# A change to a kernel

A Trainium2 kernel in raw Bass. Each change is traced through the code before it is run; then its result is given, and at the end why.

## The inputs

From the reference program:

~~~python
kernel_name = 'mk_hybrid_d1_jaxref_r8_9868c2'
~~~

The reference program's inputs, by name, type and shape:

~~~text
L0_attn_a_x: float32 [2, 1024, 128]
L0_attn_a_W_query: float32 [128, 128]
L0_attn_a_W_key: float32 [128, 128]
L0_attn_a_W_value: float32 [128, 128]
L0_attn_a_W_proj: float32 [128, 128]
L0_attn_a_b_proj: float32 [128]
L0_attn_b_in_proj_w: float32 [384, 128]
L0_attn_b_in_proj_b: float32 [384]
L0_attn_b_out_w: float32 [128, 128]
L0_attn_b_out_b: float32 [128]
L0_ffn_Wr: float32 [8, 128]
L0_ffn_br: float32 [8]
L0_ffn_Wl1: float32 [8, 128, 512]
L0_ffn_bl1: float32 [8, 512]
L0_ffn_Wl2: float32 [8, 256, 128]
L0_ffn_bl2: float32 [8, 128]
L0_ffn_biases_N: float32 [8]
~~~

## The kernel

This version passes the check below. Parts that the changes do not touch are left out, as marked.

~~~python
from contextlib import ExitStack
import concourse.bass as bass
from concourse import mybir
F32 = mybir.dt.float32
BF16 = mybir.dt.bfloat16
F32R = mybir.dt.float32r
ALU = mybir.AluOpType
ACT = mybir.ActivationFunctionType
AX = mybir.AxisListType
P = 128
BATCH, TOKENS, DIM = 2, 1024, 128
ROLL = 32
TILES = TOKENS // P
QUADS = BATCH * 2
QT = 4
QCOLS = QT * P
EPS = 1e-5
A_HEADS, A_DIM = 16, 8
GROUP = 4
GROUPS = A_HEADS // GROUP
UNITS = BATCH * GROUPS
PARTS = 3
PAIR_ROWS = PARTS * PARTS * A_DIM
MAX_ROWS_FROM = PAIR_ROWS + PARTS
SCORE_ROWS = MAX_ROWS_FROM + PARTS
VCOLS = A_DIM + 1
A_SCALE = float(A_DIM) ** -0.5
EXPERTS, HID = 8, 256
B_HEADS, B_DIM, WIN = 8, 16, 64
B_PAIRS = B_HEADS // 2
WINS_PER_QUAD = QCOLS // WIN
B_SCALE = float(B_DIM) ** -0.5
NEG_BIG = -1e30
NEG_HUGE = -3e38
STEPS = []
for _c in range(2):
    for _j in range(4 * _c + 4):
        _q = max(P * _j, QCOLS * _c)
        STEPS.append((_c, _j, _q, QCOLS * (_c + 1) - _q))
N_STEPS = len(STEPS)
DIAG = [s for s, (c, j, q, w) in enumerate(STEPS) if q == P * j]
LAST_STEP = [3, N_STEPS - 1]
ROUNDS = []
for _i in range(TILES):
    for _h in range(GROUP):
        for _kc in range(1 + (_i >= QT)):
            ROUNDS.append((_i, _h, _kc, min(QCOLS, P * (_i + 1) - QCOLS * _kc)))
N_ROUNDS = len(ROUNDS)
HALF_ROUNDS = QT * GROUP
RING = 3
AHEAD = 3
def stage_plan():
    plan = [("S1", r) for r in range(AHEAD)] + [("CTX_PREV", 1), ("MAX", 1)]
    work = sum(w for _, _, _, w in ROUNDS) / sum(GROUP * w for _, _, _, w in STEPS)
    r, done1, done2 = AHEAD, sum(ROUNDS[r][3] for r in range(AHEAD)), 0
    maxed = False
    def rounds_until(goal):
        nonlocal r, done1
        while r < N_ROUNDS and done1 < goal:
            plan.append(("S1", r))
            done1 += ROUNDS[r][3]
            r += 1
    for s in range(N_STEPS):
        for half in range(2):
            plan.append(("S2", 2 * s + half))
            done2 += 2 * STEPS[s][3]
            if half and s >= 1:
                plan.append(("PV", s - 1))
                if s - 1 == LAST_STEP[0]:
                    plan.append(("CTX_COPY", 0))
                if s - 1 == LAST_STEP[0] + 1:
                    plan.append(("CTX", 0))
            rounds_until(done2 * work)
        if not maxed and r >= HALF_ROUNDS + RING and s >= 7:
            plan.append(("MAX_NEXT", 0))
            maxed = True
    rounds_until(1 << 30)
    plan += [("PV", N_STEPS - 1), ("CTX_COPY", 1)]
    return plan
PLAN = stage_plan()
EARLY = {2: "NORM", 6: "TURN", 8: "ROUTER", 12: "ROUTER_EXP", 19: "WEIGHTS"}
ITEMS = [(n, f) for n in range(EXPERTS) for f in range(2)]
TURN_AT = 4
X_LOW_AT = 5
ROUTE_AT = 6
ROUTE_EXP_AT = 8
WEIGHTS_AT = 14
DOWN_LAG = 3
FINISH_AT = (1, 3, 5, 7)
Y_TURN_AT = DOWN_LAG + 1
Y_ADD_AT = Y_TURN_AT + 1
K_ACT, K_DVE, K_POOL = range(0, 4), range(4, 6), range(6, 8)
FIRST_QK_AT, FIRST_K_AT, FIRST_V_AT = 8, 9, 14
def b_plan():
    plan = []
    pairs = QUADS * QT
    for t in range(pairs + 5):
        c, j = t // QT + 1, t % QT
        if t < pairs:
            plan.append(("S", t))
        for kind, lag in (("T", 2), ("O", 4), ("W", 3), ("Y", 5)):
            if 0 <= t - lag < pairs:
                plan.append((kind, t - lag))
        if t < pairs:
            plan.append(("E", t))
        if t >= 5 and (t - 5) % QT == QT - 1:
            plan.append(("ADD", (t - 5) // QT))
        if c < QUADS:
            plan += [[("STEPS", 2 * QUADS + c)], [("NORM", 2 * QUADS + c)], [("QK", c), ("K_MASK", 2 * c)],
                     [("K_MASK", 2 * c + 1), ("V", c)]][j]
        plan += {13: [("STEPS", 3 * QUADS)], 14: [("NORM", 3 * QUADS)], 15: [("ROUTER", 0)],
                 17: [("ROUTER_EXP", 0)], 20: [("WEIGHTS", 0)]}.get(t, [])
    return plan
B_PLAN = b_plan()
class Chain:
    def __init__(self, eng, sem):
        self.eng, self.sem, self.n = eng, sem, 0
    def add(self, ins):
        self.n += 1
        return ins.then_inc(self.sem, 1)
    def settle(self):
        if self.n:
            self.eng.wait_ge(self.sem, self.n)
def build(nc, x, w_q, w_k, w_v, w_proj, b_proj, b_in_wt, b_in_b, b_in_b_t, b_out_wt, b_out_b,
          wr_t, br, wl1, bl1_t, wl2, bl2, biases, ident, ident_bf, causal, key_rows,
          expert_rows, head_mask, order, out):
    with ExitStack() as ctx:
        def sb(name, shape, dt=F32):
            return ctx.enter_context(nc.sbuf_tensor(name, shape, dt))
        def sem(name):
            return ctx.enter_context(nc.semaphore(name))
        q_dram = nc.dram_tensor("q_parts", [BATCH, 2, A_HEADS, 2 * PARTS - 1, A_DIM, QCOLS], BF16).ap()
        k_dram = nc.dram_tensor("k_parts", [BATCH, A_HEADS, PARTS, A_DIM, TOKENS], BF16).ap()
        xs = sb("x_rolled", [P, BATCH * TILES, DIM])
        xn = sb("x_normed", [P, QT, DIM])
        xn_t = sb("x_normed_t", [P, BATCH, TOKENS + ROLL])
        ident_s = sb("ident_s", [P, P])
        ident_b = sb("ident_b", [P, P], BF16)
        causal_s = sb("causal_s", [P, P], BF16)
        wa = sb("attn_a_weights", [P, 4, DIM])
        bproj_s = sb("bproj_s", [P, DIM])
        stats = sb("stats", [P, QT, 6])
        mv = sb("mean_var", [P, QT, 2])
        var_eps = sb("var_eps", [P, QT])
        minus_half = sb("minus_half", [P, QT])
        rstd = sb("rstd", [P, QT])
        v_s = sb("v_ones", [P, BATCH * TILES, A_HEADS, VCOLS])
        neg_max = sb("neg_max", [P, 2, GROUP, TILES])
        max_joined = sb("max_joined", [P, GROUP, QT])
        max_rest = sb("max_rest", [P, GROUP, QT])
        max_parts = sb("max_parts", [P, PARTS, GROUP, QT], BF16)
        max_t = sb("max_t", [PARTS * GROUP * QT, P], BF16)
        ctx_s = sb("ctx_s", [P, QCOLS])
        ctx_rec = sb("ctx_rec", [P, QT, GROUP])
# ... lines 155 to 164 left out
        with ExitStack() as early:
            region = early.enter_context(nc.sbuf_tensor("stacked_q_k", [P, BATCH, A_HEADS * TOKENS], F32))
            probs = early.enter_context(nc.sbuf_tensor("probs", [P, 2, GROUP, QCOLS], F32))
            scratch = early.enter_context(nc.sbuf_tensor("scratch", [P, 8, QCOLS], F32))
# ... lines 169 to 177 left out
        before = nc.sbuf_bytes_remaining
# ... lines 179 to 215 left out
        ps = ctx.enter_context(nc.psum_tensor("ps", [P, 8, QCOLS], F32))
        MISC = 7
# ... lines 218 to 283 left out
        s_y_t = sem("y_transposed")
        s_added = sem("y_added")
        s_bqk = sem("b_qk_done")
        s_bq_c = sem("b_q_copied")
# ... lines 288 to 304 left out
        def rolled(dram, b):
            full = TILES - 1
            yield (xs[:, b * TILES:b * TILES + full, :],
                   dram[b, ROLL:ROLL + full * P, :].rearrange("(t p) d -> p t d", p=P))
            yield xs[0:P - ROLL, b * TILES + full, :], dram[b, ROLL + full * P:TOKENS, :]
            yield xs[P - ROLL:P, b * TILES + full, :], dram[b, 0:ROLL, :]
        def quad_cols(c):
            return c // 2, ROLL + (c % 2) * QCOLS
        def b_banks(c):
            return (MISC, 6) if c == 0 else (0, 1)
        def norm_bank(g):
            return 0 if g in (QUADS, 3 * QUADS) else MISC
# ... lines 317 to 340 left out
        def norm_dve(dve, chain, g):
            for _ in norm_steps(dve, chain, g):
                pass
        def norm_pool(pool, g):
            pool.wait_ge(s_var, g + 1)
            if g:
                pool.wait_ge(s_normed, QT * g)
            nc.gpsimd.tensor_tensor(rstd[:], var_eps[:], minus_half[:], ALU.pow).then_inc(s_std, 1)
        def norm_pe(pe, g, bank=MISC):
            pe.wait_ge(s_normed, QT * (g + 1))
            for t in range(QT):
                ins = nc.tensor.transpose(ps[:, bank, t * P:(t + 1) * P], xn[:, t, :], ident_s[:])
            ins.then_inc(s_norm_t, 1)
        def norm_copy(act, g, r=None, bank=MISC):
            b, col = quad_cols(g % QUADS)
            act.wait_ge(s_norm_t, g + 1)
            if r is not None:
                if r >= 2:
                    act.wait_ge(s_up, 2 * len(ITEMS) * (r - 1))
                nc.scalar.copy(xh[:, r % 2, :], ps[:, bank, :]).then_inc(s_xh, 1)
            nc.scalar.copy(xn_t[:, b, col:col + QCOLS], ps[:, bank, :]).then_inc(s_xt, 1)
            if g < QUADS and g % 2:
                nc.scalar.copy(xn_t[:, b, 0:ROLL], ps[:, MISC, QCOLS - ROLL:QCOLS]).then_inc(s_xt, 1)
        PARTS_OUT = 2 * 16 * (3 * PARTS - 1)
        def xt_count(g):
            return g + 1 + (2 if g >= 3 else 1 if g >= 1 else 0)
# ... lines 367 to 383 left out
        def load_w2(sp):
            sp.wait_ge(s_wlo, 4)
            for f in range(2):
                sp.dma_start(scratch[:, 0:4, :].rearrange("p a (n f d) -> p (a n) f d", n=2, f=2)[:, :, f, :],
                             wl2[:, f * P:(f + 1) * P, :].rearrange("n h d -> h n d")).then_inc(s_w2, 16)
        W_PIECES = EXPERTS + EXPERTS // 2
        def w_piece(m):
            if m < EXPERTS:
                return scratch[:, m, :], w1_hi[:, m, :], w1_lo[:, m, :]
            e = slice(2 * (m - EXPERTS), 2 * (m - EXPERTS) + 2)
            raw = scratch[:, m - EXPERTS, :].rearrange("p (n f d) -> p n f d", n=2, f=2)
            return raw, w2_hi[:, e], w2_lo[:, e]
        def w_piece_at(u, sh):
            s, half = divmod(sh, 2)
            plain = [t for t in range(N_STEPS) if t not in DIAG]
            if u > GROUPS and half and s in plain:
                m = (u - GROUPS - 1) * len(plain) + plain.index(s)
                return m if m < W_PIECES else None
            return None
        @block.sync
        def _(sp):
# ... lines 405 to 438 left out
            for n in range(2 * UNITS):
# ... lines 440 to 446 left out
                sp.dma_start(q_rows[b][MAX_ROWS_FROM:SCORE_ROWS, half, hg * GROUP:(hg + 1) * GROUP, :]
                             .rearrange("r h (t q) -> r (h t) q", q=P), max_t[:]).then_inc(s_maxd, 16)
            sp.wait_ge(s_added, 3 * QUADS)
            for b in range(BATCH):
                for src, dst in rolled(out, b):
                    sp.dma_start(dst, src).then_inc(s_out, 16)
            sp.wait_ge(s_out, 96)
        W_ALL = 16 * 13
        @block.gpsimd
        def _(pool):
# ... lines 457 to 488 left out
            def mask_of(u, s):
                d = len(DIAG) * u + DIAG.index(s)
                pool.wait_ge(s_probs, GROUP * (N_STEPS * u + s + 1))
                tile = probs[:, s % 2, :, 0:P]
                nc.gpsimd.affine_select(out=tile, in_=tile, compare_op=ALU.is_ge, fill=0.0, base=0,
                                        pattern=[[0, GROUP], [1, P]], channel_multiplier=-1).then_inc(s_masked, 1)
            max_parts_of(0, 0)
            for u in range(UNITS):
                for kind, n in PLAN:
                    if kind == "S2" and n % 2 and n // 2 in DIAG:
                        mask_of(u, n // 2)
                    if kind == "S2" and u == UNITS - 1 and EARLY.get(n) == "NORM":
                        norm_pool(pool, QUADS)
                    if kind == "S2" and w_piece_at(u, n) is not None:
# ... lines 503 to 510 left out
            def b_k_mask(c, heads):
                pool.wait_ge(s_bk1, c + 1)
                if c >= 2:
                    pool.wait_ge(s_bs, QT * (c - 1))
                for h in heads:
                    nc.gpsimd.tensor_scalar(bk_s[:, c % 2, h, :], bk1_s, mask_s[:, h:h + 1], None, ALU.mult)\
                        .then_inc(s_bkp, 1)
            def expert_items(f_index, items):
                for i in items:
                    if f_index == QUADS - 1 and i - FIRST_K_AT - 2 in (0, 2):
                        b_k_mask(0, [K_POOL[(i - FIRST_K_AT - 2) // 2]])
                    k = len(ITEMS) * f_index + i
                    pool.wait_ge(s_gate, k + 1)
                    pool.wait_ge(s_wide_c, k // 2 + 1)
                    if k >= 2:
                        pool.wait_ge(s_lo, k - 1)
                    nc.gpsimd.tensor_tensor(hidden[:, k % 2, :], gated[:, k % 2, :], ew_wide[:, (k // 2) % 2, :],
                                            ALU.mult).then_inc(s_hid, 1)
# ... lines 529 to 536 left out
            def moe(g0, r0):
                for c in range(QUADS):
                    expert_items(r0 + c, (0, 1))
                    if c + 1 < QUADS or g0 == QUADS:
                        norm_pool(pool, g0 + c + 1)
                    expert_items(r0 + c, range(2, len(ITEMS)))
            moe(QUADS, 0)
            for kind, n in B_PLAN:
                if kind == "STEPS":
                    norm_pool(pool, n)
                if kind == "K_MASK" and n % 2 == 0:
                    b_k_mask(n // 2, K_POOL)
            moe(3 * QUADS, QUADS)
        @block.scalar
        def _(act):
            def parts_act(n):
                act.wait_ge(s_qk_psum, n + 1)
                if n >= 4:
                    act.wait_ge(s_parts_out, PARTS_OUT)
                p = part_s[:, n % 2, n // 2 % 2]
                nc.scalar.copy(p[:, 0, :], ps[:, n % 2, :]).then_inc(s_part1, 1)
            def parts_act2(n):
                act.wait_ge(s_rest, n + 1)
                nc.scalar.copy(part_s[:, n % 2, n // 2 % 2, 1, :], rest_s[:, n % 2, :]).then_inc(s_part2, 1)
            def v_act(c):
                act.wait_ge(s_v_psum, c + 1)
                nc.scalar.copy(v_s[:, c * QT:(c + 1) * QT, :, 0:A_DIM],
                               ps[:, 2 + c % 2, :].rearrange("p (t h d) -> p t h d", t=QT, h=A_HEADS)).then_inc(s_v, 1)
# ... lines 565 to 573 left out
            def max_copy(u, half):
                n = 2 * u + half
                act.wait_ge(s_maxt, n + 1)
                if n:
                    act.wait_ge(s_maxd, 16 * n)
                nc.scalar.copy(max_t[:], max_bank(ps)).then_inc(s_maxc, 1)
            def exps(u, sh):
                s, half = divmod(sh, 2)
                c, j, q, w = STEPS[s]
                k = N_STEPS * u + s
                if k >= 2 and half == 0:
                    act.wait_ge(s_pv, k - 1)
                for h in (2 * half, 2 * half + 1):
                    n = GROUP * k + h
                    act.wait_ge(s_s2, n + 1)
                    nc.scalar.activation(probs[:, s % 2, h, 0:w], ps[:, RING + n % RING, 0:w], ACT.Exp,
                                         scale=A_SCALE).then_inc(s_probs, 1)
            def ctx_copy(u, half):
                n = 2 * u + half
                act.wait_ge(s_pv, N_STEPS * u + LAST_STEP[half] + 1)
                if n:
                    act.wait_ge(s_ctx_t, n)
                nc.scalar.copy(ctx_s[:], ps[:, 6, :]).then_inc(s_ctx_copied, 1)
            def ctx_finish(b, halves=(0, 1)):
                for k in halves:
                    act.wait_ge(s_ctxf_t, 2 * b + k + 1)
                    if b and k == 0:
                        act.wait_ge(s_proj, 2)
                    bank = k if b == 0 else 6
                    nc.scalar.copy(ctx_t[:, k * QCOLS:(k + 1) * QCOLS], ps[:, bank, :]).then_inc(s_ctxf, 1)
                    if k == 0:
                        nc.scalar.copy(ctx_t[:, TOKENS:TOKENS + ROLL], ps[:, bank, 0:ROLL]).then_inc(s_ctxf, 1)
            def router_exp(g, r):
                act.wait_ge(s_rshift, r + 1)
                nc.scalar.activation(r_s[5], r_s[4], ACT.Exp).then_inc(s_rexp, 1)
            def ew_copy(r, banks=(MISC, MISC - 1)):
                act.wait_ge(s_ew_t, r + 1)
                nc.scalar.copy(ew_rows[0:PARTS * EXPERTS, r % 2, :], ew_bank(ps, banks[0])).then_inc(s_ew_c, 1)
                nc.scalar.copy(ew_t[0:EXPERTS, r % 2, :], ps[0:EXPERTS, banks[1], :]).then_inc(s_ew_c, 1)
            max_copy(0, 0)
            for u in range(UNITS):
                for kind, n in PLAN:
                    if kind == "S2":
                        exps(u, n)
                        m = w_piece_at(u, n)
                        if m is not None:
# ... lines 620 to 624 left out
                            nc.scalar.copy(hi, raw).then_inc(s_whi, 1)
                        early = EARLY.get(n) if u == UNITS - 1 else None
                        if early == "TURN":
                            norm_copy(act, QUADS, 0, 0)
                        if early == "ROUTER_EXP":
                            router_exp(QUADS, 0)
                        if early == "WEIGHTS":
                            ew_copy(0, (0, 1))
                    if kind == "MAX":
# ... lines 634 to 640 left out
            def b_q_copy(c):
                act.wait_ge(s_bqk, 2 * c + 1)
                if c >= 2:
                    act.wait_ge(s_bs, QT * (c - 1))
                nc.scalar.activation(bq_s[:, c % 2, :], ps[:, b_banks(c)[0], :], ACT.Identity, bias=b_bin[:, 0:1])\
                    .then_inc(s_bq_c, 1)
            def b_k_copy(c):
                act.wait_ge(s_bqk, 2 * c + 2)
                if c:
                    act.wait_ge(s_bkp, len(K_POOL) * c)
                    act.wait_ge(s_bkd, len(K_DVE) * c)
                nc.scalar.activation(bk1_s, ps[:, b_banks(c)[1], :], ACT.Identity, bias=b_bin[:, 1:2]).then_inc(s_bk1, 1)
            def b_k_mask(c, heads):
                for h in heads:
                    nc.scalar.activation(bk_s[:, c % 2, h, :], ps[:, b_banks(c)[1], :], ACT.Identity,
                                         bias=mask_bias[:, h:h + 1], scale=mask_s[:, h:h + 1]).then_inc(s_bk_c, 1)
            def high(k):
                act.wait_ge(s_hid, k + 1)
                if k >= 3:
                    act.wait_ge(s_down, k - 2)
                nc.scalar.copy(hid_hi[:, k % 3, :], hidden[:, k % 2, :]).then_inc(s_hi, 1)
            def expert_items(f, pieces):
                for i, (n, half) in enumerate(ITEMS):
# ... lines 664 to 675 left out
                    nc.scalar.activation(silu_s[:, k % 2, :], ps[:, 2 * (k % 2), :], ACT.Silu,
                                         bias=bl1_s[:, n, half:half + 1]).then_inc(s_silu, 1)
                    if i or f % QUADS:
                        high(k - 1)
                    if i in pieces:
                        pieces[i]()
            def y_copy(f):
                act.wait_ge(s_down, len(ITEMS) * (f + 1))
                if f:
                    act.wait_ge(s_y_t, f)
                nc.scalar.copy(y_s, ps[:, 5, :]).then_inc(s_y_c, 1)
            def moe(g0, r0):
                for c in range(QUADS):
                    pieces = {}
                    if c + 1 < QUADS:
                        pieces = {TURN_AT: lambda c=c: norm_copy(act, g0 + c + 1, r0 + c + 1),
                                  ROUTE_EXP_AT: lambda c=c: router_exp(g0 + c + 1, r0 + c + 1),
                                  WEIGHTS_AT: lambda c=c: ew_copy(r0 + c + 1)}
                    elif g0 == QUADS:
                        pieces = {TURN_AT: lambda: norm_copy(act, 2 * QUADS), FIRST_QK_AT: lambda: b_q_copy(0),
                                  FIRST_K_AT: lambda: b_k_copy(0)}
                        for h in K_ACT:
                            pieces[FIRST_K_AT + 1 + h] = lambda h=h: b_k_mask(0, [h])
                    if r0 + c == 0:
                        pieces[FINISH_AT[0]] = lambda: ctx_finish(1, (0,))
                        pieces[FINISH_AT[1]] = lambda: ctx_finish(1, (1,))
                    expert_items(r0 + c, pieces)
                high(len(ITEMS) * (r0 + QUADS) - 1)
                y_copy(r0 + QUADS - 1)
            act.wait_ge(s_late, 1)
            moe(QUADS, 0)
            def b_exp(p):
                act.wait_ge(s_bshift, p + 1)
                nc.scalar.activation(b_p[:, p % 3], b_p[:, p % 3], ACT.Exp, scale=B_SCALE).then_inc(s_bexp, 1)
            def b_pt_copy(p):
                act.wait_ge(s_bpt, p + 1)
                if p >= 2:
                    act.wait_ge(s_bo, p - 1)
                nc.scalar.copy(b_pt[:, p % 2], ps[:, 4, :].rearrange("p (g q) -> p g q", g=B_PAIRS)).then_inc(s_bpt_c, 1)
            def b_ot_copy(p):
                act.wait_ge(s_bot, p + 1)
                if p >= 2:
                    act.wait_ge(s_by, p - 1)
                nc.scalar.copy(b_ot[:, p % 2, :], ps[:, MISC, 0:P]).then_inc(s_bot_c, 1)
            for kind, n in B_PLAN:
                if kind == "NORM":
                    norm_copy(act, n, QUADS if n == 3 * QUADS else None, norm_bank(n))
                if kind == "QK":
                    b_q_copy(n)
                    b_k_copy(n)
                if kind == "K_MASK":
                    b_k_mask(n // 2, K_ACT[2 * (n % 2):2 * (n % 2) + 2])
                if kind == "E":
# ... lines 729 to 731 left out
                if kind == "O":
                    b_ot_copy(n)
                if kind == "ROUTER_EXP":
                    router_exp(3 * QUADS, QUADS)
                if kind == "WEIGHTS":
                    ew_copy(QUADS, (0, 1))
            moe(3 * QUADS, QUADS)
        @block.vector
        def _(dve):
# ... lines 741 to 751 left out
            def row_max(u, r):
                i, h, kc, w = ROUNDS[r]
                n = N_ROUNDS * u + r
                dve.wait_ge(s_s1, n + 1)
                if u and r == 0:
                    dve.wait_ge(s_maxp, 2 * u)
                nc.vector.tensor_reduce(neg_max[:, kc, h, i:i + 1], ps[:, n % RING, 0:w], AX.X, ALU.max,
                                        negate=True).then_inc(s_s1_read, 1)
                if r == N_ROUNDS - 1:
                    dve.wait_ge(s_s1_read, n + 1)
                    nc.vector.tensor_tensor(max_joined[:], neg_max[:, 0, :, QT:TILES], neg_max[:, 1, :, QT:TILES],
                                            ALU.min).then_inc(s_joined, 1)
# ... lines 764 to 779 left out
            def project(b, halves=(0, 1)):
                for k in halves:
                    c = 2 * b + k
                    dve.wait_ge(s_proj, c + 1)
                    x4 = xs[:, c * QT:(c + 1) * QT, :]
                    chain.settle()
                    nc.vector.tensor_tensor(x4, ps[:, k + 1 if b == 0 else 6, :].rearrange("p (t d) -> p t d", t=QT), x4, ALU.add)\
                        .then_inc(s_proj_read, 1)
                    dve.wait_ge(s_proj_read, c + 1)
                    chain.add(nc.vector.tensor_tensor(x4, x4, bproj_s[:].unsqueeze(1).to_broadcast([P, QT, DIM]), ALU.add))
            def x_low_steps(g, r):
                b, col = quad_cols(g % QUADS)
                dve.wait_ge(s_xt, xt_count(g))
                dve.wait_ge(s_xh, r + 1)
                if r >= 2:
                    dve.wait_ge(s_up, 2 * len(ITEMS) * (r - 1))
                nc.vector.tensor_tensor(xl[:, r % 2, :], xn_t[:, b, col:col + QCOLS], xh[:, r % 2, :].bitcast(F32),
                                        ALU.subtract).then_inc(s_xl, 1)
                yield
# ... lines 799 to 890 left out
            def route(g, r, bank=MISC):
                for _ in route_steps(g, r, bank):
                    pass
            for r in range(N_ROUNDS):
                row_max(0, r)
            for u in range(UNITS):
                for kind, n in PLAN:
# ... lines 898 to 901 left out
                    if kind == "CTX_PREV" and u % GROUPS:
                        ctx_norm(u - 1, 1)
                    early = EARLY.get(n) if kind == "S2" and u == UNITS - 1 else None
                    if early == "NORM":
                        norm_dve(dve, chain, QUADS)
                    if early == "ROUTER":
                        dve.wait_ge(s_w, W_ALL)
                        for _ in x_low_steps(QUADS, 0):
# ... lines 910 to 915 left out
            def low(k):
                dve.wait_ge(s_hi, k + 1)
                if k >= 3:
                    dve.wait_ge(s_down, k - 2)
                nc.vector.tensor_tensor(hid_lo[:, k % 3, :], hidden[:, k % 2, :], hid_hi[:, k % 3, :].bitcast(F32),
                                        ALU.subtract).then_inc(s_lo, 1)
            def b_v(c):
                for k in range(2):
                    dve.wait_ge(s_bv, 2 * c + k + 1)
                    if c >= 2:
                        dve.wait_ge(s_bo, QT * (c - 1))
                    for e in range(2):
                        lanes = slice(WIN * e, WIN * (e + 1))
                        src = ps[lanes, b_banks(c)[k], :].rearrange("p (w g e d) -> p w g e d", w=4, g=B_PAIRS, e=2)[:, :, :, e, :]
                        bias = b_bv[lanes, :].rearrange("p (g e d) -> p g e d", g=B_PAIRS, e=2)[:, :, e, :]
                        for w in range(4):
                            nc.vector.tensor_tensor(b_vbd[lanes, c % 2, 4 * k + w, :, e * B_DIM:(e + 1) * B_DIM],
                                                    src[:, w], bias, ALU.add).then_inc(s_bv_c, 1)
            def b_k_mask(c, heads):
                dve.wait_ge(s_bk1, c + 1)
                if c >= 2:
                    dve.wait_ge(s_bs, QT * (c - 1))
                for h in heads:
                    nc.vector.tensor_scalar(bk_s[:, c % 2, h, :], bk1_s, mask_s[:, h:h + 1], None, ALU.mult)\
                        .then_inc(s_bkd, 1)
            def expert_items(f, between):
                def take(i):
                    for steps, first, count in between:
                        if i >= first:
                            for _ in range(count):
                                if next(steps, "end") == "end":
                                    break
                for i, (n, half) in enumerate(ITEMS):
# ... lines 949 to 953 left out
                    nc.vector.scalar_tensor_tensor(out=gated[:, k % 2, :], in0=ps[:, 2 * (k % 2) + 1, :],
                                                   scalar=bl1_s[:, n, 2 + half:3 + half], in1=silu_s[:, k % 2, :],
                                                   op0=ALU.add, op1=ALU.mult).then_inc(s_gate, 1)
                    take(i)
                    if i or f % QUADS:
                        low(k - 1)
                        take(i)
                    if i == Y_ADD_AT and f % QUADS:
                        y_add(f - 1)
                    if f == 0 and i in FINISH_AT[2:]:
                        project(1, (FINISH_AT.index(i) - 2,))
                    if f == QUADS - 1 and i - FIRST_K_AT - 1 in range(len(K_DVE)):
                        b_k_mask(0, [K_DVE[i - FIRST_K_AT - 1]])
                    if f == QUADS - 1 and i == FIRST_V_AT + 1:
                        b_v(0)
                for steps, _, _ in between:
                    for _ in steps:
                        pass
            def y_add(f):
                dve.wait_ge(s_y_t, f + 1)
                x4 = xs[:, (f % QUADS) * QT:(f % QUADS + 1) * QT, :]
                chain.settle()
                nc.vector.tensor_tensor(x4, ps[:, 6, :].rearrange("p (t d) -> p t d", t=QT), x4, ALU.add)\
                    .then_inc(s_added, 1)
                dve.wait_ge(s_added, f + 1 + (QUADS if f >= QUADS else 0))
            def moe(g0, r0):
                for c in range(QUADS):
                    between = []
                    if c + 1 < QUADS:
                        between = [(norm_steps(dve, chain, g0 + c + 1), 0, 2),
                                   (x_low_steps(g0 + c + 1, r0 + c + 1), X_LOW_AT, 1),
                                   (route_steps(g0 + c + 1, r0 + c + 1), ROUTE_AT, 2)]
                    elif g0 == QUADS:
                        between = [(norm_steps(dve, chain, 2 * QUADS), 0, 2)]
                    expert_items(r0 + c, between)
                low(len(ITEMS) * (r0 + QUADS) - 1)
                y_add(r0 + QUADS - 1)
            dve.wait_ge(s_late, 1)
            moe(QUADS, 0)
            def b_shift(p, take):
                dve.wait_ge(s_bs, p + 1)
                s = ps[:, 2 + p % 2, :].rearrange("p (h k) -> p h k", h=B_HEADS)
                if p >= 3:
                    dve.wait_ge(s_bpt, p - 2)
                chain.add(nc.vector.tensor_reduce(b_mx[:, p % 2], s, AX.X, ALU.max))
                max_at = chain.n
                take(1)
                dve.wait_ge(s_dve, max_at)
                nc.vector.tensor_tensor(b_p[:, p % 3], s, b_mx[:, p % 2].unsqueeze(2).to_broadcast([P, B_HEADS, WIN]),
                                        ALU.subtract).then_inc(s_bshift, 1)
            def b_sums(p, take):
                dve.wait_ge(s_bexp, p + 1)
                if p >= 4:
                    dve.wait_ge(s_bo_n, p - 3)
                chain.add(nc.vector.tensor_reduce(b_sum[:, p % 4], b_p[:, p % 3], AX.X, ALU.add))
                sum_at = chain.n
                take(2)
                dve.wait_ge(s_dve, sum_at)
                chain.add(nc.vector.reciprocal(b_rec[:, p % 4], b_sum[:, p % 4]))
                rec_at[p] = chain.n
            rec_at = {}
            def b_norm(p):
                dve.wait_ge(s_bo, p + 1)
                dve.wait_ge(s_dve, rec_at[p])
                if p >= 2:
                    dve.wait_ge(s_bot, p - 1)
                nc.vector.tensor_tensor(b_o[:, p % 2, :].rearrange("p (h d) -> p h d", h=B_HEADS),
                                        ps[:, 6, 0:DIM].rearrange("p (h d) -> p h d", h=B_HEADS),
                                        b_rec[:, p % 4].unsqueeze(2).to_broadcast([P, B_HEADS, B_DIM]),
                                        ALU.mult).then_inc(s_bo_n, 1)
            def b_add(c):
                dve.wait_ge(s_by, QT * (c + 1))
                x4 = xs[:, c * QT:(c + 1) * QT, :]
                chain.settle()
                chain.add(nc.vector.scalar_tensor_tensor(out=x4, in0=ps[:, 5, :].rearrange("p (t d) -> p t d", t=QT),
                                                         scalar=2.0, in1=x4, op0=ALU.mult, op1=ALU.add))
                chain.settle()
                nc.vector.tensor_tensor(x4, x4, b_bout.unsqueeze(1).to_broadcast([P, QT, DIM]), ALU.add)\
                    .then_inc(s_added, 1)
                dve.wait_ge(s_added, QUADS + c + 1)
            steps = iter(())
            def take(count):
                for _ in range(count):
                    next(steps, None)
            for kind, n in B_PLAN:
                if kind == "STEPS":
                    steps = norm_steps(dve, chain, n)
                if kind in ("NORM", "WEIGHTS"):
                    for _ in steps:
                        pass
                if kind == "ROUTER":
                    for _ in x_low_steps(3 * QUADS, QUADS):
                        pass
                    steps = route_steps(3 * QUADS, QUADS, 0)
                if kind == "V":
                    b_v(n)
                if kind == "K_MASK" and n % 2 == 0:
                    b_k_mask(n // 2, K_DVE)
                if kind == "S":
                    b_shift(n, take)
                    if n:
                        b_sums(n - 1, take)
                if kind == "T" and n == QUADS * QT - 2:
                    b_sums(n + 1, take)
                if kind == "W":
                    b_norm(n)
                    take(2)
                if kind == "ADD":
                    b_add(n)
            moe(3 * QUADS, QUADS)
        @block.tensor
        def _(pe):
            pe.wait_ge(s_const, 48)
            pe.wait_ge(s_wa, 80)
            pe.wait_ge(s_ctx_clear, 1)
            for b in range(BATCH):
                for g in (2 * b, 2 * b + 1):
                    if g:
                        pe.wait_ge(s_xt, xt_count(g - 1))
                    norm_pe(pe, g)
                pe.wait_ge(s_xt, xt_count(2 * b + 1))
                for k in range(2):
                    cols = xn_t[:, b, k * QCOLS:(k + 1) * QCOLS]
                    for s in range(2):
                        n = 4 * b + 2 * k + s
                        if n >= 2:
                            pe.wait_ge(s_rest, n - 1)
                        nc.tensor.matmul(ps[:, n % 2, :], wa[:, s, :], cols, start=True, stop=True).then_inc(s_qk_psum, 1)
                    c = 2 * b + k
                    if c >= 2:
                        pe.wait_ge(s_v, c - 1)
                    for t in range(QT):
                        ins = nc.tensor.matmul(ps[:, 2 + c % 2, t * P:(t + 1) * P], cols[:, t * P:(t + 1) * P],
                                               wa[:, 2, :], start=True, stop=True)
                    ins.then_inc(s_v_psum, 1)
            pe.wait_ge(s_v, QUADS)
            pe.wait_ge(s_ones, 1)
            def score_queries(u, r):
                i, h, kc, w = ROUNDS[r]
                b, hg = divmod(u, GROUPS)
                n = N_ROUNDS * u + r
                if r == 0:
                    pe.wait_ge(s_rows[u], 16 * 9)
                    pe.wait_ge(s_fixed, 16 * 2 * BATCH)
                if n >= RING:
                    pe.wait_ge(s_s1_read, n - RING + 1)
                diagonal = kc == i // QT
                ins = nc.tensor.matmul(ps[:, n % RING, 0:w],
                                       q_rows[b][0:MAX_ROWS_FROM, i // QT, hg * GROUP + h, i % QT * P:(i % QT + 1) * P],
# ... lines 1103 to 1107 left out
            def turn_max(u, half):
                n = 2 * u + half
                pe.wait_ge(s_maxp, n + 1)
                if half == 0 and u:
                    pe.wait_ge(s_ctx_n, 2 * (u - 1) + 1)
                if half and u:
                    pe.wait_ge(s_ctx_n, 2 * u)
                if n:
                    pe.wait_ge(s_maxc, n)
                nc.tensor.transpose(max_bank(ps), max_parts[:].rearrange("p a h t -> p (a h t)"), ident_b[:])\
                    .then_inc(s_maxt, 1)
            def score_keys(u, sh):
                s, pair = divmod(sh, 2)
                c, j, q, w = STEPS[s]
                b, hg = divmod(u, GROUPS)
                if sh == 0:
# ... lines 1124 to 1132 left out
            def weigh_values(u, s):
                c, j, q, w = STEPS[s]
                b, hg = divmod(u, GROUPS)
                pe.wait_ge(s_probs, GROUP * (N_STEPS * u + s + 1))
                if s in DIAG:
                    pe.wait_ge(s_masked, len(DIAG) * u + DIAG.index(s) + 1)
                if j == 0 and (u or c):
                    pe.wait_ge(s_ctx_copied, 2 * u + c)
                for h in range(GROUP):
# ... lines 1142 to 1145 left out
            def turn_ctx(u, half):
                n = 2 * u + half
                pe.wait_ge(s_ctx_copied, n + 1)
                if n:
                    pe.wait_ge(s_ctx_n, n)
                if half == 0:
                    pe.wait_ge(s_maxc, 2 * u + 2)
                else:
                    pe.wait_ge(s_maxc, min(2 * u + 3, 2 * UNITS))
                for t in range(QT):
                    ins = nc.tensor.transpose(ps[:, MISC, t * P:(t + 1) * P], ctx_s[:, t * P:(t + 1) * P], ident_s[:])
                ins.then_inc(s_ctx_t, 1)
            def turn_context(b, k, bank):
                for t in range(QT):
                    ins = nc.tensor.transpose(ps[:, bank, t * P:(t + 1) * P], ctx_tok[:, k * QT + t, :], ident_s[:])
                ins.then_inc(s_ctxf_t, 1)
            def project_context(b, k, bank):
                for t in range(QT):
                    col = ROLL + (k * QT + t) * P
                    ins = nc.tensor.matmul(ps[:, bank, t * P:(t + 1) * P], ctx_t[:, col:col + P], wa[:, 3, :],
                                           start=True, stop=True)
                ins.then_inc(s_proj, 1)
            def finish_batch_0():
                pe.wait_ge(s_ctx_n, 2 * GROUPS)
                pe.wait_ge(s_s1_read, N_ROUNDS * (GROUPS + 1))
                for k in range(2):
                    turn_context(0, k, k)
                pe.wait_ge(s_ctxf, 3)
                for k in range(2):
                    project_context(0, k, k + 1)
                pe.wait_ge(s_proj_read, 2)
            def finish_batch_1(step):
                k = step % 2
                if step == 0:
                    pe.wait_ge(s_ctx_n, 4 * GROUPS)
                if step < 2:
                    if step:
                        pe.wait_ge(s_ctxf, 3 + 2)
                    turn_context(1, k, 6)
                else:
                    if k == 0:
                        pe.wait_ge(s_ctxf, 3 + 3)
                    else:
                        pe.wait_ge(s_proj_read, 2 + 1)
                    project_context(1, k, 6)
            def router(g, r, bank=MISC):
                b, col = quad_cols(g % QUADS)
                pe.wait_ge(s_xt, xt_count(g))
                for t in range(QT):
                    ins = nc.tensor.matmul(ps[:, bank, t * EXPERTS:(t + 1) * EXPERTS],
                                           xn_t[:, b, col + t * P:col + (t + 1) * P], wr_s, start=True, stop=True)
                ins.then_inc(s_router, 1)
            def turn_weights(g, r, banks=(MISC, MISC - 1)):
                pe.wait_ge(s_ew, r + 1)
                rows = ew_bank(ps, banks[0])
                for t in range(QT):
                    nc.tensor.transpose(rows[:, t * P:(t + 1) * P], ew_parts[:, t].rearrange("p q n -> p (q n)"), ident_b[:])
                if r == 1:
                    pe.wait_ge(s_proj_read, 4)
                if r >= QUADS or r % QUADS >= 2:
                    pe.wait_ge(s_added, max(r - 1, QUADS) + QUADS if r >= QUADS else r - 1)
                for t in range(QT):
                    ins = nc.tensor.transpose(ps[0:EXPERTS, banks[1], t * P:(t + 1) * P], r_s[8][:, t, :], ident_s[:])
                ins.then_inc(s_ew_t, 1)
            for r in range(N_ROUNDS):
                score_queries(0, r)
                if r == HALF_ROUNDS + RING:
                    turn_max(0, 0)
            for u in range(UNITS):
                for kind, n in PLAN:
                    if kind == "S1" and u + 1 < UNITS:
                        score_queries(u + 1, n)
                    if kind == "S2":
                        score_keys(u, n)
                    if kind == "PV":
                        weigh_values(u, n)
                    if kind == "MAX":
                        turn_max(u, 1)
                    if kind == "MAX_NEXT" and u + 1 < UNITS:
                        turn_max(u + 1, 0)
                    if kind == "CTX":
                        turn_ctx(u, 0)
                    if kind == "CTX_PREV" and u % GROUPS:
                        turn_ctx(u - 1, 1)
                    early = EARLY.get(n) if kind == "S2" and u == UNITS - 1 else None
                    if early == "TURN":
                        norm_pe(pe, QUADS, 0)
                    if early == "ROUTER":
                        pe.wait_ge(s_w, W_ALL)
                        router(QUADS, 0, 1)
                    if early == "WEIGHTS":
                        turn_weights(QUADS, 0, (0, 1))
                if u % GROUPS == GROUPS - 1:
                    turn_ctx(u, 1)
                if u == GROUPS - 1:
                    finish_batch_0()
            def products(dst, w_hi, w_lo, v_hi, v_lo, start, stop):
                nc.tensor.matmul(dst, w_lo, v_hi, start=start, stop=False)
                nc.tensor.matmul(dst, w_hi, v_lo, start=False, stop=False)
                return nc.tensor.matmul(dst, w_hi, v_hi, start=False, stop=stop)
            def expert_items(f, pieces):
                pe.wait_ge(s_ew_c, 2 * (f + 1))
                pe.wait_ge(s_xl, f + 1)
                def down(k):
                    i = k % len(ITEMS)
                    n, half = ITEMS[i]
                    pe.wait_ge(s_lo, k + 1)
                    products(ps[:, 5, :], w2_hi[:, n, half, :], w2_lo[:, n, half, :], hid_hi[:, k % 3, :],
                             hid_lo[:, k % 3, :], False, i == len(ITEMS) - 1).then_inc(s_down, 1)
                for i, (n, half) in enumerate(ITEMS):
                    k = len(ITEMS) * f + i
                    if half == 0:
                        if k:
                            pe.wait_ge(s_wide_c, k // 2)
                        nc.tensor.matmul(ps[:, 4, :], exp_rows[:, n, :], ew_rows[0:PARTS * EXPERTS, f % 2, :],
                                         start=True, stop=True).then_inc(s_wide, 1)
                    if k >= 2:
                        pe.wait_ge(s_gate, k - 1)
                    for s in range(2):
                        h = s * HID + half * P
                        products(ps[:, 2 * (k % 2) + s, :], w1_hi[:, n, h:h + P], w1_lo[:, n, h:h + P],
                                 xh[:, f % 2, :], xl[:, f % 2, :], True, True).then_inc(s_up, 1)
                    if i == DOWN_LAG:
                        if f:
                            pe.wait_ge(s_y_c, f)
                        nc.tensor.matmul(ps[:, 5, :], bl2_s[0:EXPERTS, :], ew_t[0:EXPERTS, f % 2, :], start=True, stop=False)
                    if i >= DOWN_LAG or f % QUADS:
                        down(k - DOWN_LAG)
                    if i == Y_TURN_AT and f % QUADS:
                        finish_y(f - 1)
                    if f == 0 and i in FINISH_AT:
                        finish_batch_1(FINISH_AT.index(i))
                    if i in pieces:
                        pieces[i]()
                if f % QUADS == QUADS - 1:
                    for k in range(len(ITEMS) * (f + 1) - DOWN_LAG, len(ITEMS) * (f + 1)):
                        down(k)
                    finish_y(f)
            def b_qk(c):
                b, col = quad_cols(c)
                pe.wait_ge(s_xt, xt_count(2 * QUADS + c))
                if c >= 2:
                    pe.wait_ge(s_bv_c, 16 * c)
                if c == 0:
                    pe.wait_ge(s_added, QUADS - 1)
                for s in range(2):
                    nc.tensor.matmul(ps[:, b_banks(c)[s], :], b_win[:, s * DIM:(s + 1) * DIM],
                                     xn_t[:, b, col:col + QCOLS], start=True, stop=True).then_inc(s_bqk, 1)
            def b_v(c):
                b, col = quad_cols(c)
                for k in range(2):
                    if k == 0:
                        pe.wait_ge(s_bq_c, c + 1)
                    else:
                        pe.wait_ge(s_bk1, c + 1)
                        pe.wait_ge(s_bk_c, len(K_ACT) * (c + 1))
                    for w in range(4):
                        at_col = col + (4 * k + w) * WIN
                        for e in range(2):
                            ins = nc.tensor.matmul(ps[WIN * e:WIN * (e + 1), b_banks(c)[k], w * P:(w + 1) * P],
                                                   xn_t[:, b, at_col:at_col + WIN], b_win[:, 2 * DIM:3 * DIM],
                                                   start=True, stop=True)
                    ins.then_inc(s_bv, 1)
            def finish_y(f):
                pe.wait_ge(s_y_c, f + 1)
                if f == QUADS - 1:
                    pe.wait_ge(s_bv_c, 16)
                if f % QUADS < QUADS - 1:
                    pe.wait_ge(s_ew_c, 2 * (f + 2))
                for t in range(QT):
                    ins = nc.tensor.transpose(ps[:, 6, t * P:(t + 1) * P], y_s[:, t * P:(t + 1) * P], ident_s[:])
                ins.then_inc(s_y_t, 1)
            def moe(g0, r0):
                for c in range(QUADS):
                    pieces = {}
                    if c + 1 < QUADS:
                        pieces = {TURN_AT: lambda c=c: norm_pe_after(pe, g0 + c + 1, r0 + c),
                                  ROUTE_AT - 1: lambda c=c: router(g0 + c + 1, r0 + c + 1),
                                  WEIGHTS_AT: lambda c=c: turn_weights(g0 + c + 1, r0 + c + 1)}
                    elif g0 == QUADS:
                        pieces = {TURN_AT: lambda c=c: norm_pe_after(pe, g0 + c + 1, r0 + c),
                                  FIRST_QK_AT: lambda: b_qk(0), FIRST_V_AT: lambda: b_v(0)}
                    expert_items(r0 + c, pieces)
            def norm_pe_after(pe, g, r):
                pe.wait_ge(s_ew_c, 2 * (r + 1))
                norm_pe(pe, g)
# ... lines 1332 to 1348 left out
            def turn_probs(p):
                pe.wait_ge(s_bexp, p + 1)
                if p:
                    pe.wait_ge(s_bpt_c, p)
                for g2 in range(B_PAIRS):
                    ins = nc.tensor.transpose(ps[:, 4, g2 * P:(g2 + 1) * P],
                                              b_p[:, p % 3, 2 * g2:2 * g2 + 2, :].rearrange("p h k -> p (h k)"), ident_s[:])
                ins.then_inc(s_bpt, 1)
            def weigh(p):
                c, t = divmod(p, QT)
                pe.wait_ge(s_bpt_c, p + 1)
                pe.wait_ge(s_bv_c, 16 * c + 16)
                if p:
                    pe.wait_ge(s_bo_n, p)
                for g2 in range(B_PAIRS):
                    for e in range(2):
                        ins = nc.tensor.matmul(ps[WIN * e:WIN * (e + 1), 6, g2 * 32:(g2 + 1) * 32],
                                               b_pt[:, p % 2, g2, WIN * e:WIN * (e + 1)], b_vbd[:, c % 2, 2 * t + e, g2, :],
                                               start=True, stop=True)
                ins.then_inc(s_bo, 1)
            def turn_out(p, free):
                pe.wait_ge(s_bo_n, p + 1)
                if p:
                    pe.wait_ge(s_bot_c, p)
                pe.wait_ge(s_xt, free)
                nc.tensor.transpose(ps[:, MISC, 0:P], b_o[:, p % 2, :], ident_s[:]).then_inc(s_bot, 1)
            def out_proj(p):
                c, t = divmod(p, QT)
                pe.wait_ge(s_bot_c, p + 1)
                if t == 0:
                    pe.wait_ge(s_added, QUADS + c)
                nc.tensor.matmul(ps[:, 5, t * DIM:(t + 1) * DIM], b_ot[:, p % 2, :], b_wout,
                                 start=True, stop=True).then_inc(s_by, 1)
            turned, free = 0, xt_count(2 * QUADS)
            for kind, n in B_PLAN:
                if kind == "NORM":
                    if n < 3 * QUADS and turned:
                        pe.wait_ge(s_bot_c, turned)
# ... lines 1387 to 1389 left out
                    free = xt_count(n)
                if kind == "QK":
                    b_qk(n)
                if kind == "V":
# ... lines 1394 to 1403 left out
                if kind == "Y":
                    out_proj(n)
                if kind == "ROUTER":
                    router(3 * QUADS, QUADS, 0)
                if kind == "WEIGHTS":
                    turn_weights(3 * QUADS, QUADS, (0, 1))
            moe(3 * QUADS, QUADS)
def max_bank(ps):
    return ps[0:PARTS * GROUP * QT, 7, 0:P // 2].bitcast(BF16)
def ew_bank(ps, bank):
    return ps[0:PARTS * EXPERTS, bank, 0:QCOLS // 2].bitcast(BF16)
def constants():
    import numpy as np
    def bf(a):
        bits = np.ascontiguousarray(a, np.float32).view(np.uint32)
        return ((bits + 0x7FFF + ((bits >> 16) & 1)) >> 16).astype(np.uint16)
    def split(a):
        parts = []
        for _ in range(PARTS):
            parts.append(bf(a))
            a = a - (parts[-1].astype(np.uint32) << 16).view(np.float32)
        return np.stack(parts)
# ... lines 1426 to 1435 left out
    return {
        "ident": np.eye(P, dtype=np.float32), "ident_bf": bf(np.eye(P)), "causal": causal,
        "key_rows": key_rows, "expert_rows": bf(rows.reshape(PARTS * EXPERTS, EXPERTS, P)), "head_mask": mask,
        "order": np.tile(np.arange(EXPERTS, 0, -1, dtype=np.float32), (P, 1)),
    }
def kernel(**inputs):
# ... lines 1442 to 1458 left out
    for name, v in arrays.items():
        v = np.ascontiguousarray(v)
        feed[f"in_{name}"] = v
        ap = nc.dram_tensor(f"in_{name}", v.shape, mybir.dt.from_np(v.dtype), kind="ExternalInput").ap()
        args[name] = ap.bitcast(BF16) if v.dtype == np.uint16 else ap
    out = nc.dram_tensor("out_x", (BATCH, TOKENS, DIM), F32, kind="ExternalOutput").ap()
# ... lines 1465 to 1468 left out
~~~

## The check

Each version is built for the chip and then run in the instruction-level simulator with its race detector on. The run must end, and the outputs must be finite and agree with the reference within bounds. A version can fail by a data race, a semaphore race, a deadlock, NaN or inf, wrong values, a read of memory that it has not written, or a refusal by the build. The simulator fills memory that was never written with NaN and refuses most reads of bytes that still belong to an earlier tile.

## Change 1, to the kernel above

~~~diff
--- before.py
+++ after.py
@@ -92,7 +92,7 @@
 K_ACT, K_DVE, K_POOL = range(0, 4), range(4, 6), range(6, 8)
 FIRST_QK_AT, FIRST_K_AT, FIRST_V_AT = 8, 9, 14
 def b_plan():
-    plan = []
+    plan = [("STEPS", 2 * QUADS + 1)]
     pairs = QUADS * QT
     for t in range(pairs + 5):
         c, j = t // QT + 1, t % QT
@@ -106,10 +106,12 @@
         if t >= 5 and (t - 5) % QT == QT - 1:
             plan.append(("ADD", (t - 5) // QT))
         if c < QUADS:
-            plan += [[("STEPS", 2 * QUADS + c)], [("NORM", 2 * QUADS + c)], [("QK", c), ("K_MASK", 2 * c)],
+            plan += [[], [("NORM", 2 * QUADS + c)], [("QK", c), ("K_MASK", 2 * c)],
                      [("K_MASK", 2 * c + 1), ("V", c)]][j]
-        plan += {13: [("STEPS", 3 * QUADS)], 14: [("NORM", 3 * QUADS)], 15: [("ROUTER", 0)],
-                 17: [("ROUTER_EXP", 0)], 20: [("WEIGHTS", 0)]}.get(t, [])
+            if j == QT - 1 and c + 1 < QUADS:
+                plan.append(("STEPS", 2 * QUADS + c + 1))
+        plan += {9: [("STEPS", 3 * QUADS)], 12: [("NORM", 3 * QUADS), ("ROUTER", 0)],
+                 15: [("ROUTER_EXP", 0)], 19: [("WEIGHTS", 0)]}.get(t, [])
     return plan
 B_PLAN = b_plan()
 class Chain:
@@ -997,7 +999,7 @@
                     dve.wait_ge(s_bpt, p - 2)
                 chain.add(nc.vector.tensor_reduce(b_mx[:, p % 2], s, AX.X, ALU.max))
                 max_at = chain.n
-                take(1)
+                take(2)
                 dve.wait_ge(s_dve, max_at)
                 nc.vector.tensor_tensor(b_p[:, p % 3], s, b_mx[:, p % 2].unsqueeze(2).to_broadcast([P, B_HEADS, WIN]),
                                         ALU.subtract).then_inc(s_bshift, 1)
@@ -1057,7 +1059,7 @@
                     b_sums(n + 1, take)
                 if kind == "W":
                     b_norm(n)
-                    take(2)
+                    take(3)
                 if kind == "ADD":
                     b_add(n)
             moe(3 * QUADS, QUADS)
~~~

### Trace

1. Hunks in order.
 - `b_plan` start: `plan = [("STEPS", 2 * QUADS + 1)]` puts STEPS 9 before t=0.
 - `b_plan` body: the j==0 slot is emptied, and STEPS c+1 follows V at j==3. In the dict, STEPS 12 goes from t=13 to 9, NORM 12 from 14 to 12, ROUTER from 15 to 12, ROUTER_EXP from 17 to 15, WEIGHTS from 20 to 19. Touched, among others: `xn`, `xn_t`, `xh`, `xl`, `r_s`, `ew_rows`, `ew_t`, PSUM banks 0, 1 and MISC, and `s_var`, `s_std`, `s_normed`, `s_norm_t`, `s_xt`, `s_router`, `s_rshift`, `s_rexp`, `s_ew`, `s_ew_c`.
 - `b_shift`: `take(1)` becomes `take(2)`, so one more generator step is issued between max and subtract.
 - W branch: `take(2)` becomes `take(3)`.

2. The plan by hand. QUADS=4, QT=4, `pairs`=16, t=0..20.
 - Head: STEPS 9.
 - t=1: S 1, E 1, NORM 9.
 - t=2: QK 1, K_MASK 2. t=3: K_MASK 3, V 1, STEPS 10.
 - t=5: NORM 10. t=7: V 2, STEPS 11.
 - t=8: S 8, T 6, O 4, W 5, Y 3, E 8, ADD 0.
 - t=9: NORM 11, STEPS 12. t=10: QK 3, K_MASK 6. t=11: K_MASK 7, V 3 (c+1=4, no STEPS).
 - t=12: S 12, T 10, O 8, W 9, Y 7, E 12, ADD 1, NORM 12, ROUTER 0.
 - t=15: ROUTER_EXP. t=16: ADD 2.
 - t=19: O 15, Y 14, WEIGHTS 0.
 - t=20: Y 15, ADD 3.
 PE, ACT, DVE and Pool walk this one list, each picking its own kinds.

3. Hunk 1: may STEPS 9 run before t=0? It normalizes quad 1 of `xs`. The `moe(QUADS, 0)` call ends with `y_add(3)`, and each `y_add` waits on its own `s_added`, so the four MoE additions are in place. On Pool, `norm_pool(pool, 9)` waits `s_var` 10 and `s_normed` 36; group 8 was drained in the last `expert_items`. Nothing is outstanding before it.

4. STEPS 10 and 11 one slot earlier: does the generator get replaced while unfinished? `steps = norm_steps(dve, chain, n)` overwrites the old one. NORM 9 at t=1 drains 9 before STEPS 10 at t=3; NORM 10 at t=5 comes before STEPS 11 at t=7; NORM 11 at t=9 precedes STEPS 12 in the same t. No generator is dropped. The body of `norm_steps` is left out, so its own waits on `xn` cannot be seen.

5. STEPS 12 at t=9 reads quad 0 after the second attention. ADD 0 stands at t=8, and `b_add(0)` ends with `dve.wait_ge(s_added, QUADS + c + 1)`, that is 5. The data is final when the statistics start.

6. Pool at t=9 to 10: `norm_pool(12)` now stands before `b_k_mask(3)`, whose `s_bkp` scores of quad 3 are likely to need at S 12. Does Pool block? It needs `s_var` 13, from DVE steps. DVE makes 2+2+3 takes in t=10 and again in t=11, 14 before S 12. Whether the variance step lies within 14 is in the left-out `norm_steps`; no finding rests on it.

7. Bank 0 at t=12. `norm_bank(12)` is 0, and V 3 at t=11 uses `b_banks(3)` = (0, 1), which DVE reads in `b_v(3)`. Formerly the norm steps of 12 came after V 3 on DVE, so `pe.wait_ge(s_normed, QT * (g + 1))` = 52 also followed those reads. Now up to 14 steps come before V 3, so 52 may be reached before the reads. The PE waits at t=12 that are printed give no order: `turn_out(8)` needs `s_bo_n` 9 (W 8, before V 3), and `weigh(9)` needs `s_bv_c` 48, not 64. The Trainium skill's PSUM page says that two engines on one bank and quadrant at once raise an error, not a stall. Lines 1387 to 1389, in the PE NORM branch, are left out and may hold a wait. This remains possible, not shown.

8. ROUTER at t=12. DVE drains `x_low_steps(12, 4)`, which waits `s_xt` 15 and `s_xh` 5. ACT reaches `norm_copy(act, 12, 4, 0)` after E 12 and O 8, waiting `s_norm_t` 13 from PE. PE reaches `router(12, 4, 0)` after `norm_pe` and waits `s_xt` 15. `xh[:, 0]` is guarded by `s_up` 96, done in the first MoE. The chain runs PE, ACT, PE and closes.

9. ROUTER_EXP at t=15 and the larger takes. ACT waits `s_rshift` 5. If a route step that waits for the exponential falls within DVE's 16 takes up to the one inside `b_shift(15)`, DVE would stop before the subtract that E 15 needs, and ACT reaches ROUTER_EXP only after E 15. Where that wait sits is in the left-out `route_steps`. Possible only.

10. WEIGHTS at t=19 on PE: `turn_weights(3 * QUADS, QUADS, (0, 1))`, so r=4. Its lines: `pe.wait_ge(s_ew, 5)`, four transposes into bank 0, then, since r >= QUADS, `pe.wait_ge(s_added, max(r - 1, QUADS) + QUADS ...)` = max(3, 4) + 4 = 8. What is `s_added` by then? First MoE: `y_add(0..3)` gives 4. Then `b_add(0)` at t=8 makes 5, `b_add(1)` at t=12 makes 6, `b_add(2)` at t=16 makes 7. The eighth is `b_add(3)`, ADD 3 at t=20.

11. Can ADD 3 run while PE stands in that wait? `b_add(3)` begins with `dve.wait_ge(s_by, QT * (c + 1))` = 16. The increments of `s_by` come one per `out_proj(p)`, on PE under kind Y. Y 14 at t=19 makes 15. Y 15 has lag 5, so it stands at t=20, after WEIGHTS 0 in PE's own stream. PE waits `s_added` 8; DVE waits `s_by` 16; the sixteenth is behind PE's wait.

12. Is there another source for the eighth `s_added`? The remaining printed writer is `y_add`, whose next calls are in `moe(3 * QUADS, QUADS)`, after the whole B_PLAN loop on DVE and needing PE. The store to `out` waits for 3 * QUADS = 12, matching 4 + 4 + 4, so there is no spare increment. Before the change, t=20 listed Y 15, ADD 3, WEIGHTS 0, so PE issued the last projection first; the move to 19 reverses exactly that. DVE itself drains the route steps at t=19 and then stops in ADD 3.

13. Weighing. The cycle in steps 10 to 12 depends on no timing and no unseen line: PE holds at 7 of 8, DVE at 15 of 16. The bank-0 question and the exponential wait depend on left-out lines. Either might show earlier in time, the former as a race, the latter as the same kind of stop. Forecast: the run hangs, with PE in `turn_weights` and DVE in `b_add(3)`.

Verdict before the run: it deadlocks (chance of passing: 3 in 100).

### Result

The version deadlocked.

~~~text
DeadlockException: Deadlock detected!
simulate(): machine quiescent with 19 timeline(s) still parked — deadlock:
  Core 0: DVE waits for PE, PE waits for DVE.
  Core 0: DVE is stuck at I-5688 (EventSemaphore, just before kernel.py:1030): b_y_done (Sem192) is 15 and must be >= 16. PE I-10503 (Matmult, kernel.py:1382) would add 1, but comes 4 instructions after I-10498, where PE is stuck.
  Core 0: PE is stuck at I-10498 (Matmult, kernel.py:1210): y_added (Sem174) is 7 and must be >= 8. DVE I-5691 (TensorTensor, kernel.py:1033) would add 1, but comes 2 instructions after I-5688, where DVE is stuck; 4 more instructions would add to it.
  Core 0: SP is stuck at I-235 (DMACopy, kernel.py:454): y_added (Se
~~~

## Trying a fix

Steps 10 to 12 found this: y_added is 7 of 8 at PE's transpose in turn_weights, b_y_done 15 of 16 at DVE's wait in b_add(3). Moving WEIGHTS to t=19 set it off; it must follow Y 15 and ADD 3, which only t=20 gives while keeping bank 1's guard.

~~~diff
--- before.py
+++ after.py
@@ -112,5 +112,5 @@
                 plan.append(("STEPS", 2 * QUADS + c + 1))
         plan += {9: [("STEPS", 3 * QUADS)], 12: [("NORM", 3 * QUADS), ("ROUTER", 0)],
-                 15: [("ROUTER_EXP", 0)], 19: [("WEIGHTS", 0)]}.get(t, [])
+                 15: [("ROUTER_EXP", 0)], 20: [("WEIGHTS", 0)]}.get(t, [])
     return plan
 B_PLAN = b_plan()
~~~

At t=20 PE issues out_proj(15) first, s_by reaches 16, b_add(3) raises s_added to 8, and turn_weights passes. The earlier STEPS, NORM, ROUTER and ROUTER_EXP and the larger takes stay. PE got past t=12 and t=15 with no race or stop reported, which weighs against the bank-0 and exponential doubts. A race reported only at the end, or a value error that the deadlock hid, remains the risk. Chance of passing: 86 in 100.

The patched version passed the check.

The run confirms that t=20 breaks the cycle; it was not run on a chip. The patch cures the fault and gives up the earlier WEIGHTS. "Must follow Y 15 and ADD 3" is too strong: PE's list needs Y 15 first, and the wait supplies ADD 3. "Only t=20" is false: an entry after the loop would do. "Bank 1's guard" is false: `b_add` reads `ps[:, 5, :]`. Bank 0's order is not proven.

## Why change 1 failed

The deciding rule comes from the code: an engine stopped in a wait does not reach its later instructions. Before the change, the order of the entries at t=20 put PE's last projection ahead of its wait. A chip would hang too; the Trainium skill's page on debugging hangs lists unsatisfiable semaphore waits as a cause.

The trace in hindsight. Steps 10 to 12 decided it, and they hold. Steps 6, 7 and 9 rested on left-out lines and said so. The result settles step 9 for this run: DVE was stuck in `b_add(3)`, past every `b_shift`, so E 15 was fed. It also settles step 6's doubt about a block on Pool before S 12. Step 7's doubt about bank 0 is untouched by the repair: the patched version has the same plan up to t=18, and its run raised no race there, but the printed lines do not name an order and nothing is shown for a chip.

To carry over. When a plan entry holding a wait is moved earlier in a list that several engines walk, find which entry produces the last count it needs, and check that nothing the producer needs, directly or through another engine, stands later on the waiting engine. Before dropping such a wait instead, look for the buffers whose accesses it orders and for other waits that order them. Here it orders PE's next write of bank 5 after the read in `b_add(3)`; PE's later `s_gate` wait in the second MoE orders that too, since DVE raises those counts after ADD 3.
